# A change to a kernel

A Trainium2 kernel in raw Bass. Each change is traced through the code before it is run; then its result is given, and at the end why.

## The inputs

From the reference program:

~~~python
kernel_name = 'mk_vit_tower_d1_tok_img1024_r4_1e751f'
~~~

The reference program's inputs, by name, type and shape:

~~~text
x: float32 [2, 1, 1024, 256]
L0_tok_W1: float32 [256, 128]
L0_tok_b1: float32 [128]
L0_tok_W2: float32 [128, 1]
L0_tok_b2: float32 [1]
L0_attn_W_kv: float32 [256, 64]
L0_attn_g_kv: float32 [64]
L0_attn_W_kdec: float32 [64, 256]
L0_attn_W_vdec: float32 [64, 256]
L0_attn_W_q: float32 [256, 128]
L0_attn_W_qdec: float32 [128, 256]
L0_attn_W_krope: float32 [256, 512]
L0_attn_W_qrope: float32 [128, 512]
L0_attn_W_o: float32 [256, 256]
L0_ffn_gate_weight: float32 [8, 256]
L0_ffn_gate_up_proj: float32 [8, 512, 256]
L0_ffn_down_proj: float32 [8, 256, 256]
L0_ffn_similarity_matrix: float32 [8, 8]
~~~

## The kernel

This version passes the check below. Parts that the changes do not touch are left out, as marked.

~~~python
from contextlib import ExitStack
import concourse.bass as bass
from concourse import mybir
F32 = mybir.dt.float32
F32R = mybir.dt.float32r
BF16 = mybir.dt.bfloat16
ALU = mybir.AluOpType
ACT = mybir.ActivationFunctionType
AX = mybir.AxisListType
P = 128
B, T, D = 2, 1024, 256
TT = B * T // P
BT = T // P
DC = D // P
HEADS, CON, ROPE = 16, 16, 32
HD = CON + ROPE
J = 4
G = HEADS // J
KVR, QR = 64, 128
E, F = 8, 256
FC = F // P
TOKH = 128
W = 512
FULL = 256
NW = B * T // W
BIG = float(2 ** 100)
LOWEST = -3.0e38
class Chain:
    def __init__(self, eng, sem, base=0):
        self.eng, self.sem, self.base, self.n = eng, sem, base, 0
    def did(self, ins):
        self.n += 1
        ins.then_inc(self.sem, 1)
        return ins
    def settle(self):
        self.eng.wait_ge(self.sem, self.base + self.n)
def head_start(eng, *sems):
    for s in sems:
        eng.sem_inc(s, 1)
def three(pe, out, stat, mov, first=True, last=True):
    (sh, sl), (mh, ml) = stat, mov
    pe.matmul(out, sh, mh, start=first, stop=False)
    pe.matmul(out, sh, ml, start=False, stop=False)
    return pe.matmul(out, sl, mh, start=False, stop=last)
def prepare(nc, d, k):
    with ExitStack() as ctx:
        def sb(name, shape, dt=F32):
            return ctx.enter_context(nc.sbuf_tensor(name, shape, dt))
        def sem(name):
            return ctx.enter_context(nc.semaphore(name))
# ... lines 51 to 82 left out
        ps = [ctx.enter_context(nc.psum_tensor(f"pa{i}", [P, W], F32)) for i in range(8)]
# ... lines 84 to 88 left out
        xn_ready, turned, xn_turned = (sem(n) for n in ("xn_ready", "turned", "xn_turned"))
# ... lines 90 to 94 left out
        with nc.Block() as block:
            @block.sync
            def _(sp):
# ... lines 98 to 101 left out
                sp.dma_start(w2[:], d["W2"]).then_inc(tok_w_in, 16)
                sp.dma_start(b2[:], d["b2"].rearrange("(p a) -> p a", a=1).to_broadcast([P, 1])).then_inc(tok_w_in, 16)
                sp.dma_start(xin[:], d["x"].rearrange("(t p) e -> p t e", p=P)).then_inc(x_in, 16)
                sp.dma_start(wq[:], d["W_q"].rearrange("(c p) r -> p c r", p=P)).then_inc(low_w_in, 16)
                sp.dma_start(wkv[:], d["W_kv"].rearrange("(c p) r -> p c r", p=P)).then_inc(low_w_in, 16)
                sp.dma_start(gkv[:], d["g_kv"].rearrange("(a r) -> a r", a=1).to_broadcast([P, KVR])).then_inc(low_w_in, 16)
                sp.dma_start(wkr[:], d["W_krope"].rearrange("(c p) n -> p c n", p=P)).then_inc(dec_w_in, 16)
                sp.dma_start(wqx[:, :, 0:J * ROPE], d["W_qrope"].rearrange("p (g n) -> p g n", g=G)).then_inc(dec_w_in, 16)
                sp.dma_start(wqx[:, :, J * ROPE:J * HD], d["W_qdec"].rearrange("p (g n) -> p g n", g=G)).then_inc(dec_w_in, 16)
                for r in range(2):
                    rows = slice(r * KVR, (r + 1) * KVR)
                    sp.dma_start(wkx[rows, :, 0:J * CON], d["W_kdec"].rearrange("p (g n) -> p g n", g=G)).then_inc(dec_w_in, 16)
                    sp.dma_start(wkx[rows, :, J * CON:], d["W_vdec"].rearrange("p (g n) -> p g n", g=G)).then_inc(dec_w_in, 16)
                sp.dma_start(k["cos"][:], d["cos"].rearrange("(t p) r -> p t r", p=P)).then_inc(tab_in, 16)
                sp.dma_start(k["sin"][:], d["sin"].rearrange("(t p) r -> p t r", p=P)).then_inc(tab_in, 16)
                sp.wait_ge(tab_in, 32)
            @block.gpsimd
            def _(pool):
# ... lines 120 to 130 left out
                                            base=0, pattern=[[1, P]], channel_multiplier=-1))
                step.did(pool.memset(lowrow[0:KVR, :], 0.0))
                step.settle()
                pool.tensor_copy(k["ident_b"][:], k["ident"][:])
                pool.tensor_copy(k["mask_qk"][:], mask1[:])
                pool.tensor_copy(k["mask_kq"][:], mask2[:]).then_inc(const_ready, 1)
                step.did(pool.memset(k["vst"][:], 0.0))
                step.settle()
                step.did(pool.memset(k["vst"][:, :, :, :, CON:CON + 1], 1.0))
                step.settle()
            def energies(pe, n):
                pe.wait_ge(hid_ready, n + 1)
                for i in range(4):
                    t = 4 * n + i
                    last = pe.matmul(ps[2][:, t:t + 1], hid[:, n % 2, i * P:(i + 1) * P], w2[:], start=True, stop=True)
                last.then_inc(en_ps, 1)
            @block.tensor
            def _(pe):
# ... lines 149 to 161 left out
                for n in range(NW):
                    pe.wait_ge(xn_ready, 4 * n + 4)
                    for c in range(DC):
# ... lines 165 to 167 left out
                        for i in range(4):
                            last = pe.transpose(ps[4 + m % 4][:, i * P:(i + 1) * P],
                                                xn[:, 4 * n + i, c * P:(c + 1) * P], k["ident"][:])
                        last.then_inc(turned, 1)
                pe.wait_ge(low_w_in, 48)
                for n in range(NW):
# ... lines 174 to 194 left out
            def _(act):
# ... lines 196 to 201 left out
                act.wait_ge(diff_ready, 1)
                act.activation(ex[:], de[:], ACT.Exp).then_inc(exp_ready, 1)
                act.wait_ge(var_ready, 1)
                act.activation(sd[:], ve[:], ACT.Sqrt).then_inc(sd_ready, 1)
                for n in range(NW):
                    for c in range(DC):
                        m = n * DC + c
                        act.wait_ge(turned, m + 1)
                        act.activation(k["xn"][:, c, n * W:(n + 1) * W], ps[4 + m % 4][:], ACT.Copy).then_inc(xn_turned, 1)
                for n in range(NW):
# ... lines 212 to 225 left out
            def _(dve):
# ... lines 227 to 248 left out
                step.settle()
                dve.tensor_scalar(ve[:], mv[:, :, 1], 1e-5, None, ALU.add).then_inc(var_ready, 1)
                dve.wait_ge(sd_ready, 1)
                step.did(dve.reciprocal(rstd[:], sd[:]))
                step.settle()
                for t in range(TT):
                    dve.tensor_scalar(xn[:, t, :], k["h"][:, t, :], mv[:, t, 0:1], rstd[:, t:t + 1],
                                      ALU.subtract, ALU.mult).then_inc(xn_ready, 1)
                dve.wait_ge(kv_sq, 2)
                step.did(dve.tensor_reduce(kvr[:], kvsq[:], AX.X, ALU.add))
                step.settle()
                dve.tensor_scalar(kvm[:], kvr[:], 1.0 / KVR, 1e-6, ALU.mult, ALU.add).then_inc(kv_mean, 1)
                dve.wait_ge(kv_sd, 1)
                step.did(dve.reciprocal(kvr[:], kvs[:]))
# ... lines 263 to 273 left out
                for n in range(NW):
                    dve.wait_ge(kv_hi, n + 1)
                    dve.scalar_tensor_tensor(out=kvtmp(k, n), in0=kvhi[:, n % 2, :].bitcast(F32), scalar=lowrow[:, 0:1],
                                             in1=ps[4 + n][:], op0=ALU.mult, op1=ALU.add).then_inc(kv_split, 1)
def kvtmp(k, n):
    return k["kv"][:, n * W:(n + 1) * W]
def chunks():
    for t in range(BT):
        for ck in range(t // 4 + 1):
            yield t, ck, min(W, (t + 1) * P - ck * W)
def steps():
    for c in range(BT // 4):
        for kt in range(4 * c + 4):
            yield c, kt, max(0, kt - 4 * c) * P
CH = list(chunks())
ST = list(steps())
NC, NS = len(CH), len(ST)
RAWS = 4
PROBS = 4
TILES = ((0, 3), (3, 6), (6, 8), (8, 8))
def slot(tiles):
    turns, pieces, projections = {1: 0, 3: 1}, {u: (2 * u - 6, 2 * u - 5) for u in range(3, 9)}, (4, 7, 10)
    where = dict(zip(projections, range(*tiles)))
    for u in range(NS):
        if u == NS - 2:
            yield "M", 0
        yield "S", u
        if u in turns:
            yield "T", turns[u]
        for x in pieces.get(u, ()):
            yield "X", x
        if u in where:
            yield "P", where[u]
        if u:
            yield "V", u - 1
    yield "V", NS - 1
    yield "O", 0
def slots(g, last):
    for b in range(B):
        half = g * 2 + b
        final = last and b == B - 1
        for j in range(J):
            more = not (final and j == J - 1)
            tiles = (0, 0) if final else TILES[j]
            ev = [e for e in slot(tiles) if more or e[0] not in "TXM"]
            yield half * J + j, half, j, b, ev
def attention(nc, k):
    with ExitStack() as ctx:
        def sb(name, shape, dt=F32):
            return ctx.enter_context(nc.sbuf_tensor(name, shape, dt))
        def sem(name):
            return ctx.enter_context(nc.semaphore(name))
        SCALE = float(1.0 / (float(HD) ** 0.5))
# ... lines 327 to 329 left out
        kraw = sb("kraw", [P, 2, J, HD])
        qd = sb("qd", [P, 2, BT, J, 2, HD])
        khl = sb("khl", [P, 2, BT, J, 2, HD], F32R)
        prob = sb("prob", [P, PROBS, W])
        mx = sb("mx", [P, 2, BT])
        mcol = sb("mcol", [P, 2, BT, 2], F32R)
        osb = sb("osb", [P, 2 * P])
        rcp = sb("rcp", [P, BT])
        kst, qa, qb = k["kst"], k["qa"], k["qb"]
        xn, qc, kv, vst, att = (k[n] for n in ("xn", "qc", "kv", "vst", "att"))
        ident, ident_b, mask_qk, mask_kq = (k[n] for n in ("ident", "ident_b", "mask_qk", "mask_kq"))
        prep = [ctx.enter_context(nc.psum_tensor(f"prep{i}", [P, W], F32)) for i in range(2)]
        mxp = [ctx.enter_context(nc.psum_tensor(f"mxp{i}", [P, W], F32)) for i in range(2)]
        sc = [ctx.enter_context(nc.psum_tensor(f"sc{i}", [P, W], F32)) for i in range(2)]
        acc = ctx.enter_context(nc.psum_tensor("acc", [P, W], F32))
        otr = ctx.enter_context(nc.psum_tensor("otr", [P, W], F32))
        (proj_done, raw_ready, arr_ready, k_turned, q_turned, kst_ready, qa_ready, qb_ready, max_ps, max_taken,
# ... lines 347 to 351 left out
        def next_half(g, b):
            return (g, 1) if b == 0 else (g + 1, 0)
        with nc.Block() as block:
            @block.tensor
            def _(pe):
                def project(g, b, n, t, turned):
                    if t >= 2:
                        pe.wait_ge(raw_ready, n * BT + (t - 1))
                    if turned is not None:
                        pe.wait_ge(kst_ready, 1 + turned)
                        pe.wait_ge(qb_ready, 1 + turned)
                    out = prep[t % 2]
                    tok = slice((b * BT + t) * P, (b * BT + t + 1) * P)
                    cols = bass.ds(g * J * ROPE, J * ROPE)
                    for c in range(DC):
                        pe.matmul(out[:, 0:J * ROPE], xn[:, c, tok], k["wkr"][:, c, cols], start=(c == 0), stop=(c == DC - 1))
                    pe.matmul(out[:, J * ROPE:J * (ROPE + HD)], qc[:, tok], k["wqx"][:, bass.ds(g, 1), :], start=True, stop=True)
                    pe.matmul(out[:, J * (ROPE + HD):7 * J * CON], kv[:, tok].bitcast(F32), k["wkx"][:, bass.ds(g, 1), :],
                              start=True, stop=True).then_inc(proj_done, 1)
                def turn(hd, j, b, hh, projected):
                    pe.wait_ge(raw_ready, projected)
                    pe.wait_ge(kst_ready, 1 + hd * 2 + hh)
                    for i in range(4):
                        last = pe.transpose(prep[0][0:2 * HD, i * P:(i + 1) * P],
                                            khl[:, b, 4 * hh + i, j].rearrange("p a r -> p (a r)").bitcast(F32), ident[:])
                    last.then_inc(k_turned, 1)
                    pe.wait_ge(qb_ready, 1 + hd * 2 + hh)
                    for i in range(4):
                        last = pe.transpose(prep[1][0:2 * HD, i * P:(i + 1) * P],
                                            qd[:, b, 4 * hh + i, j].rearrange("p a r -> p (a r)"), ident[:])
                    last.then_inc(q_turned, 1)
                def maximum(hd, r, x):
                    t, ck, w = CH[x]
                    pe.wait_ge(kst_ready, 1 + hd * 2 + (1 + t // 4))
                    pe.wait_ge(qb_ready, 1 + hd * 2 + (1 + t // 4))
                    if x < 2:
                        pe.wait_ge((mrow_ready, mrow2_ready)[x], 1 + hd)
                    else:
                        pe.wait_ge(max_taken, 1 + hd * NC + (x - 1))
                    out = mxp[x % 2]
                    q = slice(t * P, (t + 1) * P)
                    diagonal = ck == t // 4
                    full = max(w, FULL)
                    keys = kst[0:2 * HD, r, ck * W:ck * W + full]
                    pe.matmul(out[:, 0:full], qa[0:2 * HD, r, q], keys, start=True, stop=False)
                    last = pe.matmul(out[:, 0:full], qb[0:2 * HD, r, q], keys, start=False, stop=not diagonal)
                    if diagonal:
                        last = pe.matmul(out[:, w - P:w], ident_b[:], mask_qk[:], start=False, stop=True)
                    last.then_inc(max_ps, 1)
                def turn_maxima(hd, r):
                    pe.wait_ge(mcol_ready, hd + 1)
                    for hh in range(2):
                        for i in range(4):
                            last = pe.transpose(mxp[hh][0:2, i * P:(i + 1) * P],
                                                mcol[:, r, 4 * hh + i, :].bitcast(F32), ident[:])
                        last.then_inc(m_turned, 1)
                def score(hd, r, u):
                    c, kt, lo = ST[u]
                    if kt == 0:
                        pe.wait_ge((mrow_ready, mrow2_ready)[c], 1 + hd + 1)
                    pe.wait_ge(exp_done, 1 + hd * NS + (u - 1) if u else 1 + hd * NS)
                    left = min(lo, W - FULL)
                    q = slice(c * W + left, (c + 1) * W)
                    key = slice(kt * P, (kt + 1) * P)
                    out = sc[u % 2]
                    diagonal = kt >= 4 * c
                    pe.matmul(out[:, left:W], kst[:, r, key], qa[:, r, q], start=True, stop=False)
                    last = pe.matmul(out[:, left:W], kst[0:2 * HD, r, key], qb[0:2 * HD, r, q], start=False, stop=not diagonal)
                    if diagonal:
                        last = pe.matmul(out[:, lo:lo + P], ident_b[:], mask_kq[:], start=False, stop=True)
                    last.then_inc(score_ps, 1)
                def values(hd, j, b, u):
                    c, kt, lo = ST[u]
                    pe.wait_ge(exp_done, 1 + hd * NS + (u + 1))
                    if u == 0:
                        pe.wait_ge(o_taken, 1 + hd)
                    for i in range(lo // P, 4):
                        last = pe.matmul(acc[32 * i:32 * i + 32, c * P:(c + 1) * P], vst[:, b, kt, j, :],
                                         prob[:, u % PROBS, i * P:(i + 1) * P], start=(kt == 0), stop=(kt == 4 * c + i))
                    last.then_inc(av_done, 1)
                def turn_output(hd):
                    pe.wait_ge(o_taken, 1 + hd + 1)
                    pe.wait_ge(att_ready, 1 + hd)
                    for c in range(2):
                        last = pe.transpose(otr[:, c * P:(c + 1) * P], osb[:, c * P:(c + 1) * P], ident[:])
                    last.then_inc(o_turned, 1)
                def group(g, last):
                    for hd, half, j, b, events in slots(g, last):
                        ng, nb = next_half(g, b)
                        nj, tb = (j + 1, b) if j < J - 1 else (0, nb)
                        before = 0 if last and b == B - 1 else TILES[j][0]
                        for what, i in events:
                            if what == "S":
                                score(hd, j % 2, i)
                            elif what == "V":
                                values(hd, j, b, i)
                            elif what == "T":
                                if j == J - 1 and i == 0:
                                    pe.wait_ge(arr_ready, 1 + half * BT + 2 * BT)
                                turn(hd + 1, nj, tb, i, half * BT + (BT + before))
                            elif what == "X":
                                maximum(hd + 1, nj % 2, i)
                            elif what == "M":
                                turn_maxima(hd + 1, nj % 2)
                            elif what == "P":
                                project(ng, nb, half + 1, i, hd * 2 + 4)
                            else:
                                turn_output(hd)
                head_start(pe, k_turned, q_turned, av_done, o_turned)
                for t in range(BT):
                    project(0, 0, 0, t, None)
                pe.wait_ge(arr_ready, 1 + BT)
                for hh in range(2):
                    turn(0, 0, 0, hh, BT)
                for x in range(NC):
                    maximum(0, 0, x)
                turn_maxima(0, 0)
                with pe.Fori(0, G - 1) as g:
                    group(g, False)
                group(G - 1, True)
            @block.scalar
            def _(act):
                def take_raw(n, t):
                    act.wait_ge(proj_done, n * BT + (t + 1))
                    if not (isinstance(n, int) and n * BT + t < RAWS):
                        act.wait_ge(arr_ready, 1 + n * BT + (t + 1 - RAWS))
                    act.activation(raw[:, t % RAWS, :], prep[t % 2][:, 0:7 * J * CON], ACT.Copy).then_inc(raw_ready, 1)
                def operands(hd, r, hh):
                    cols = slice(hh * W, (hh + 1) * W)
                    act.wait_ge(k_turned, 1 + hd * 2 + (hh + 1))
                    if not (isinstance(hd, int) and hd < 2):
                        act.wait_ge(av_done, 1 + hd * NS - NS)
                    act.activation(kst[0:2 * HD, r, cols], prep[0][0:2 * HD, :], ACT.Copy).then_inc(kst_ready, 1)
                    act.wait_ge(q_turned, 1 + hd * 2 + (hh + 1))
                    act.activation(qa[0:2 * HD, r, cols], prep[1][0:2 * HD, :], ACT.Copy).then_inc(qa_ready, 1)
                def max_rows(hd, r):
                    act.wait_ge(m_turned, hd * 2 + 1)
                    act.activation(qa[2 * HD:2 * HD + 2, r, 0:W], mxp[0][0:2, :], ACT.Copy).then_inc(mrow_ready, 1)
                def exponential(hd, u):
                    lo = ST[u][2]
                    act.wait_ge(score_ps, hd * NS + (u + 1))
                    if not (isinstance(hd, int) and hd * NS + u < PROBS):
                        act.wait_ge(av_done, 1 + hd * NS + (max(0, u + 1 - PROBS)))
                    act.activation(prob[:, u % PROBS, lo:W], sc[u % 2][:, lo:W], ACT.Exp, scale=SCALE).then_inc(exp_done, 1)
                def group(g, last):
                    for hd, half, j, b, events in slots(g, last):
                        for what, i in events:
                            if what == "S":
                                exponential(hd, i)
                            elif what == "T":
                                operands(hd + 1, (j + 1) % 2, i)
                            elif what == "M":
                                max_rows(hd + 1, (j + 1) % 2)
                            elif what == "P":
                                take_raw(half + 1, i)
                head_start(act, kst_ready, exp_done, mrow_ready)
                for t in range(BT):
                    take_raw(0, t)
                for hh in range(2):
                    operands(0, 0, hh)
                max_rows(0, 0)
                with act.Fori(0, G - 1) as g:
                    group(g, False)
                group(G - 1, True)
            @block.gpsimd
            def _(pool):
                def arrange(n, b):
                    PSTEP = 2 * BT
                    if not (isinstance(n, int) and n < 2):
                        pool.wait_ge(k_turned, 1 + n * (2 * J) - 2 * J)
                        pool.wait_ge(q_turned, 1 + n * (2 * J) - 2 * J)
                        pool.wait_ge(av_done, 1 + n * (NS * J) - NS * J)
                    for t in range(BT):
                        u, w = t % 2, t % RAWS
                        pool.wait_ge(raw_ready, n * BT + (t + 1))
                        rope = raw[:, w, 0:2 * J * ROPE].rearrange("p (h r) -> p h r", r=ROPE)
                        cos = k["cos"][:, t:t + 1, :].to_broadcast([P, 2 * J, ROPE])
                        pool.tensor_tensor(roc[:, u], rope, cos, ALU.mult)
# ... lines 530 to 538 left out
                        pool.tensor_copy(vst[:, b, t, :, 0:CON],
                                         raw[:, w, v0:].rearrange("p (h r) -> p h r", r=CON)).then_inc(pool_step, 1)
                        pool.wait_ge(pool_step, n * PSTEP + (2 * t + 1))
                        for r in range(2):
                            pool.tensor_tensor(qd[:, b, t, :, r, CON:HD], roc[:, u, J:2 * J], ros[:, u, J:2 * J], ALU.add)
                        pool.tensor_tensor(kraw[:, u, :, CON:HD], roc[:, u, 0:J], ros[:, u, 0:J], ALU.add)
                        pool.tensor_tensor(khl[:, b, t, :, 0, CON:HD], roc[:, u, 0:J], ros[:, u, 0:J],
                                           ALU.add).then_inc(pool_step, 1)
                        pool.wait_ge(pool_step, n * PSTEP + (2 * t + 2))
                        pool.tensor_tensor(khl[:, b, t, :, 1, :], kraw[:, u], khl[:, b, t, :, 0, :].bitcast(F32),
# ... lines 549 to 556 left out
            def _(dve):
                def low_queries(hd, r, hh):
                    cols = slice(hh * W, (hh + 1) * W)
                    dve.wait_ge(qa_ready, hd * 2 + (hh + 1))
                    dve.tensor_tensor(qb[0:2 * HD, r, cols], prep[1][0:2 * HD, :],
                                      qa[0:2 * HD, r, cols].bitcast(F32), ALU.subtract).then_inc(qb_ready, 1)
                def maximum(hd, x):
                    t, ck, w = CH[x]
                    dve.wait_ge(max_ps, hd * NC + (x + 1))
                    dve.tensor_reduce(k["pmax"][:, ck, t:t + 1], mxp[x % 2][:, 0:w], AX.X, ALU.max).then_inc(max_taken, 1)
                def maxima(hd, r):
                    dve.wait_ge(max_taken, 1 + hd * NC + NC)
                    dve.tensor_tensor(mx[:, r], k["pmax"][:, 0, :], k["pmax"][:, 1, :], ALU.max).then_inc(dve_step, 1)
                    dve.wait_ge(dve_step, hd * 2 + 1)
                    dve.tensor_scalar(mcol[:, r, :, 0], mx[:, r], -1.0, None, ALU.mult).then_inc(dve_step, 1)
                    dve.wait_ge(dve_step, hd * 2 + 2)
                    dve.scalar_tensor_tensor(out=mcol[:, r, :, 1], in0=mx[:, r], scalar=-1.0,
                                             in1=mcol[:, r, :, 0].bitcast(F32), op0=ALU.mult, op1=ALU.subtract).then_inc(mcol_ready, 1)
                def max_rows(hd, r):
                    dve.wait_ge(m_turned, hd * 2 + 2)
                    dve.tensor_copy(qa[2 * HD:2 * HD + 2, r, W:2 * W], mxp[1][0:2, :]).then_inc(mrow2_ready, 1)
                def group(g, last):
                    for hd, half, j, b, events in slots(g, last):
                        for what, i in events:
                            if what == "T":
                                low_queries(hd + 1, (j + 1) % 2, i)
                            elif what == "X":
                                maximum(hd + 1, i)
                            elif what == "M":
                                maxima(hd + 1, (j + 1) % 2)
                                max_rows(hd + 1, (j + 1) % 2)
                        dve.wait_ge(av_done, 1 + hd * NS + NS)
                        dve.wait_ge(o_turned, 1 + hd)
                        dve.tensor_copy(osb[:], acc[:, 0:2 * P]).then_inc(o_taken, 1)
                        dve.wait_ge(o_turned, 1 + hd + 1)
                        o = otr[:, 0:2 * P].rearrange("p (t r) -> p t r", t=BT)
                        dve.wait_ge(att_ready, 1 + hd)
                        dve.reciprocal(rcp[:], o[:, :, CON]).then_inc(o_step, 1)
                        dve.wait_ge(o_step, hd + 1)
                        dst = att[:, b * BT:(b + 1) * BT, bass.ds((g * J + j) * CON, CON)]
                        dve.tensor_tensor(dst, o[:, :, 0:CON],
                                          rcp[:].rearrange("p (t a) -> p t a", a=1).to_broadcast([P, BT, CON]),
                                          ALU.mult).then_inc(att_ready, 1)
                head_start(dve, qb_ready, max_taken, mrow2_ready, o_taken, att_ready)
                for hh in range(2):
                    low_queries(0, 0, hh)
                for x in range(NC):
                    maximum(0, x)
                maxima(0, 0)
                max_rows(0, 0)
# ... lines 607 to 609 left out
def experts(nc, d, k):
    with ExitStack() as ctx:
        def sb(name, shape, dt=F32):
            return ctx.enter_context(nc.sbuf_tensor(name, shape, dt))
        def sem(name):
            return ctx.enter_context(nc.semaphore(name))
        att, h, ident = k["att"], k["h"], k["ident"]
# ... lines 617 to 638 left out
        R = {n: sb("r_" + n, [P, TT, E]) for n in ("lg", "ex", "p", "eq", "cd", "f1", "f2", "p2", "wd", "cb")}
        S = {n: sb("s_" + n, [P, TT]) for n in ("mx", "sum", "r", "m1", "m2", "c", "w1", "w2", "t")}
        rank = sb("rank", [P, E])
        M = {n: sb("m_" + n, [P, E, E]) for n in ("sim", "ms", "eq", "cd", "map", "id", "t")}
        V = {n: sb("v_" + n, [P, E]) for n in ("pres", "prim", "neg", "bs", "c", "go", "stay")}
# ... lines 644 to 646 left out
        ps = [ctx.enter_context(nc.psum_tensor(f"pc{i}", [P, W], F32)) for i in range(8)]
# ... lines 648 to 655 left out
        with nc.Block() as block:
            @block.sync
            def _(sp):
                sp.dma_start(wo[:], d["W_o"].rearrange("(c p) n -> p c n", p=P)).then_inc(wo_in, 16)
                sp.dma_start(gw[:], d["gateT"].rearrange("(c p) e -> p c e", p=P)).then_inc(gw_in, 16)
                sp.dma_start(M["sim"][:].rearrange("p a b -> p (a b)"),
                             d["sim"].rearrange("a b -> (a b)").rearrange("(o n) -> o n", o=1).to_broadcast([P, E * E])).then_inc(gw_in, 16)
                with sp.Fori(0, E // 2) as e2:
                    for u in range(2):
                        e = e2 * 2 + u
                        sp.wait_ge(w_split, 1 + e2 * 2)
                        sp.dma_start(gu[:, u], d["guT"][bass.ds(e, 1)].rearrange("o (c p) f -> p (o c) f", p=P)).then_inc(ex_in[u], 16)
                        sp.dma_start(dn[:, u], d["dnT"][bass.ds(e, 1)].rearrange("o (c p) f -> p (o c) f", p=P)).then_inc(ex_in[u], 16)
                sp.wait_ge(acc_done, 1 + E * NW)
                sp.dma_start(d["out"].rearrange("(t p) e -> p t e", p=P), h[:]).then_inc(out_done, 16)
# ... lines 671 to 688 left out
            def _(pe):
# ... lines 690 to 721 left out
                pe.wait_ge(const2, 2)
                pe.matmul(ps[5][:, 0:E], ones[:], V["pres"][:], start=True, stop=True).then_inc(pres_ps, 1)
                pe.wait_ge(cb_ready, 1)
                pe.wait_ge(y_lo, NW * DC)
# ... lines 726 to 738 left out
                def down(e, u, n):
                    it = e * NW + n
                    r = n % 2
                    pe.wait_ge(hml_ready, it * FC + FC)
                    pe.wait_ge(acc_done, 1 + it)
                    for i in range(4):
                        tok = slice(i * P, (i + 1) * P)
                        for fc in range(FC):
                            last = three(pe, ps[4 + i][:, 0:D], (hmh[:, r, fc, tok], hml[:, r, fc, tok]),
                                         (dnh[:, u, fc, :], dnl[:, u, fc, :]), fc == 0, fc == FC - 1)
                        last.then_inc(dn_ps, 1)
                def pair(e2, first):
                    for u in range(2):
                        for n in range(NW):
                            e = e2 * 2 + u
                            up(e, u, n)
                            if n:
                                down(e, u, n - 1)
                            elif not (first and u == 0):
                                down(e - 1, 1 - u, NW - 1)
# ... lines 759 to 761 left out
                down(E - 1, 1, NW - 1)
            @block.scalar
            def _(act):
                def high_weights(e2, u, first):
                    act.wait_ge(ex_in[u], e2 * 32 + 32)
                    if not first:
                        act.wait_ge(dn_ps, 1 + e2 * (8 * NW) + (u - 1) * (4 * NW))
                        act.wait_ge(w_split, 1 + e2 * 2 + (u - 1))
                    act.activation(guh[:, u], gu[:, u], ACT.Copy)
                    act.activation(dnh[:, u], dn[:, u], ACT.Copy).then_inc(w_hi, 1)
                for n in range(NW):
                    for c in range(DC):
                        m = n * DC + c
# ... lines 775 to 786 left out
                act.wait_ge(lg_max, 1)
                act.activation(R["ex"][:], R["lg"][:], ACT.Exp).then_inc(ex_ready, 1)
                def pair(e2, first, more):
                    for u in range(2):
                        for n in range(NW):
# ... lines 792 to 809 left out
            def _(dve):
                step = Chain(dve, dve_step)
                def did(ins):
                    step.did(ins)
                    step.settle()
                for t in range(TT):
                    dve.wait_ge(o_ps, t + 1)
                    dve.tensor_tensor(h[:, t, :], h[:, t, :], ps[4 + t % 4][:, 0:D], ALU.add).then_inc(h_ready, 1)
                dve.wait_ge(h_ready, TT)
                for t in range(TT):
# ... lines 820 to 823 left out
                step.settle()
                dve.tensor_scalar(ve[:], mv[:, :, 1], 1e-5, None, ALU.add).then_inc(var_ready, 1)
                dve.wait_ge(sd_ready, 1)
                did(dve.reciprocal(rstd[:], sd[:]))
                dve.wait_ge(at_turned, NW * DC)
                for t in range(TT):
                    dve.tensor_scalar(xn[:, t, :], h[:, t, :], mv[:, t, 0:1], rstd[:, t:t + 1],
                                      ALU.subtract, ALU.mult).then_inc(xn_ready, 1)
                for n in range(NW):
                    for c in range(DC):
# ... lines 834 to 837 left out
                def wide(s):
                    return S[s][:].rearrange("p (t a) -> p t a", a=1).to_broadcast([P, TT, E])
                def each(v):
                    return v[:].rearrange("p (a e) -> p a e", a=1).to_broadcast([P, TT, E])
# ... lines 842 to 850 left out
                def largest(src, m, f):
                    did(dve.tensor_reduce(S[m][:], R[src][:], AX.X, ALU.max))
                    did(dve.tensor_tensor(R["eq"][:], R[src][:], wide(m), ALU.is_equal))
                    did(dve.tensor_tensor(R["cd"][:], R["eq"][:], each(iot), ALU.mult))
                    did(dve.tensor_reduce(S["c"][:], R["cd"][:], AX.X, ALU.max))
                    did(dve.tensor_tensor(R[f][:], each(iot), wide("c"), ALU.is_equal))
# ... lines 857 to 868 left out
                def over_i(v):
                    return v[:].rearrange("p (a e) -> p a e", a=1).to_broadcast([P, E, E])
                def over_j(v):
                    return v[:].rearrange("p (e a) -> p e a", a=1).to_broadcast([P, E, E])
# ... lines 873 to 891 left out
                step.settle()
                dve.tensor_reduce(R["cb"][:], prod[:], AX.X, ALU.add).then_inc(cb_ready, 1)
                dve.wait_ge(cb_ready, 1)
                head_start(dve, hm_ready, acc_done)
                def gated(it, r):
                    for fc in range(FC):
                        dve.wait_ge(sg_ready, it * FC + (fc + 1))
                        dve.tensor_tensor(hm[:, r, fc, :], sg[:, r, fc, :], ps[2 * fc + 1][:], ALU.mult).then_inc(hm_ready, 1)
                    for fc in range(FC):
                        dve.wait_ge(hmh_ready, it * FC + (fc + 1))
                        dve.tensor_tensor(hml[:, r, fc, :], hm[:, r, fc, :], hmh[:, r, fc, :].bitcast(F32), ALU.subtract).then_inc(hml_ready, 1)
                def add_down(it, e, n):
                    for i in range(4):
                        t = 4 * n + i
                        dve.wait_ge(dn_ps, it * 4 + (i + 1))
                        last = dve.scalar_tensor_tensor(out=h[:, t, :], in0=ps[4 + i][:, 0:D],
                                                        scalar=R["cb"][:, t, bass.ds(e, 1)], in1=h[:, t, :],
                                                        op0=ALU.mult, op1=ALU.add)
                    last.then_inc(acc_done, 1)
                def pair(e2, first):
                    for u in range(2):
                        for n in range(NW):
                            it = e2 * (2 * NW) + (u * NW + n)
                            gated(it, n % 2)
                            if n:
                                add_down(it - 1, e2 * 2 + u, n - 1)
                            elif not (first and u == 0):
                                add_down(it - 1, e2 * 2 + (u - 1), NW - 1)
# ... lines 920 to 923 left out
def tower(nc, d):
    with ExitStack() as ctx:
        def sb(name, shape, dt=F32):
            return ctx.enter_context(nc.sbuf_tensor(name, shape, dt))
        k = {
            "h": sb("h", [P, TT, D]),
            "cos": sb("cos", [P, BT, ROPE]), "sin": sb("sin", [P, BT, ROPE]),
            "ident": sb("ident", [P, P]), "ident_b": sb("ident_b", [P, P], BF16),
            "mask_qk": sb("mask_qk", [P, P], BF16), "mask_kq": sb("mask_kq", [P, P], BF16),
            "pmax": sb("pmax", [P, 2, BT]),
        }
        with ExitStack() as inner:
            def sbi(name, shape, dt=F32):
                return inner.enter_context(nc.sbuf_tensor(name, shape, dt))
            att = sb("att", [P, TT, D])
# ... lines 939 to 952 left out
_WEIGHTS = ['L0_tok_W1', 'L0_tok_b1', 'L0_tok_W2', 'L0_tok_b2', 'L0_attn_W_kv', 'L0_attn_g_kv', 'L0_attn_W_kdec',
            'L0_attn_W_vdec', 'L0_attn_W_q', 'L0_attn_W_qdec', 'L0_attn_W_krope', 'L0_attn_W_qrope', 'L0_attn_W_o']
def kernel(**inputs):
# ... lines 956 to 973 left out
    d = {n: nc.dram_tensor("in_" + n, a.shape, mybir.dt.from_np(a.dtype), kind="ExternalInput").ap()
         for n, a in arrays.items()}
    d["out"] = nc.dram_tensor("out_h", (B * T, D), F32, kind="ExternalOutput").ap()
# ... lines 977 to 980 left out
~~~

## The check

Each version is built for the chip and then run in the instruction-level simulator with its race detector on. The run must end, and the outputs must be finite and agree with the reference within bounds. A version can fail by a data race, a semaphore race, a deadlock, NaN or inf, wrong values, a read of memory that it has not written, or a refusal by the build. The simulator fills memory that was never written with NaN and refuses most reads of bytes that still belong to an earlier tile. The race detector takes semaphore waits and drains, with what follows from them, as order. Queue order serves between TensorE's matmuls and transposes, except in the row-tile case below; on another engine it does not order a compute instruction's write after an earlier compute instruction's read, whatever the distance. It also counts as data races, when nothing orders them, two engines on one PSUM bank and 32-partition quadrant, reads included; two matmuls from different row tiles of one tiling mode into one bank and quadrant; and two Pool instructions in which different Q7 cores both read or both write the same 16 partitions, the cores being counted from each operand's start partition. A wait on an engine's compute instruction covers its earlier compute instructions. Most reads of SBUF or PSUM bytes last written under another tensor's name are refused, padding included.

## Change 1, to the kernel above

~~~diff
--- before.py
+++ after.py
@@ -134,6 +134,10 @@
                 pool.tensor_copy(k["ident_b"][:], k["ident"][:])
                 pool.tensor_copy(k["mask_qk"][:], mask1[:])
                 pool.tensor_copy(k["mask_kq"][:], mask2[:]).then_inc(const_ready, 1)
+                step.did(pool.tensor_tensor(k["fold"][:], k["ident"][:, 0:32], k["ident"][:, 32:64], ALU.add))
+                for i in range(2, 4):
+                    step.settle()
+                    step.did(pool.tensor_tensor(k["fold"][:], k["fold"][:], k["ident"][:, 32 * i:32 * i + 32], ALU.add))
                 step.did(pool.memset(k["vst"][:], 0.0))
                 step.settle()
                 step.did(pool.memset(k["vst"][:, :, :, :, CON:CON + 1], 1.0))
@@ -289,25 +293,18 @@
 ST = list(steps())
 NC, NS = len(CH), len(ST)
 RAWS = 4
-PROBS = 4
+PROBS = 8
 TILES = ((0, 3), (3, 6), (6, 8), (8, 8))
 def slot(tiles):
-    turns, pieces, projections = {1: 0, 3: 1}, {u: (2 * u - 6, 2 * u - 5) for u in range(3, 9)}, (4, 7, 10)
-    where = dict(zip(projections, range(*tiles)))
-    for u in range(NS):
-        if u == NS - 2:
-            yield "M", 0
-        yield "S", u
-        if u in turns:
-            yield "T", turns[u]
-        for x in pieces.get(u, ()):
-            yield "X", x
-        if u in where:
-            yield "P", where[u]
-        if u:
-            yield "V", u - 1
-    yield "V", NS - 1
-    yield "O", 0
+    first, after = tiles
+    order = """S2 T0 S3 P0 S4 X0 X1 V0 T1 S5 X2 X3 S6 X4 P1 S7 X5 S8 X6 X7 S9 P2 X8 X9 S10 X10 X11
+               V1 S11 M0 V2 N0 N1 O0"""
+    for event in order.split():
+        what, i = event[0], int(event[1:])
+        if what != "P":
+            yield what, i
+        elif first + i < after:
+            yield what, first + i
 def slots(g, last):
     for b in range(B):
         half = g * 2 + b
@@ -315,7 +312,7 @@
         for j in range(J):
             more = not (final and j == J - 1)
             tiles = (0, 0) if final else TILES[j]
-            ev = [e for e in slot(tiles) if more or e[0] not in "TXM"]
+            ev = [e for e in slot(tiles) if more or e[0] not in "NTXM"]
             yield half * J + j, half, j, b, ev
 def attention(nc, k):
     with ExitStack() as ctx:
@@ -333,11 +330,11 @@
         prob = sb("prob", [P, PROBS, W])
         mx = sb("mx", [P, 2, BT])
         mcol = sb("mcol", [P, 2, BT, 2], F32R)
-        osb = sb("osb", [P, 2 * P])
+        osb = sb("osb", [P, 2, W])
         rcp = sb("rcp", [P, BT])
         kst, qa, qb = k["kst"], k["qa"], k["qb"]
         xn, qc, kv, vst, att = (k[n] for n in ("xn", "qc", "kv", "vst", "att"))
-        ident, ident_b, mask_qk, mask_kq = (k[n] for n in ("ident", "ident_b", "mask_qk", "mask_kq"))
+        ident, ident_b, mask_qk, mask_kq, fold = (k[n] for n in ("ident", "ident_b", "mask_qk", "mask_kq", "fold"))
         prep = [ctx.enter_context(nc.psum_tensor(f"prep{i}", [P, W], F32)) for i in range(2)]
         mxp = [ctx.enter_context(nc.psum_tensor(f"mxp{i}", [P, W], F32)) for i in range(2)]
         sc = [ctx.enter_context(nc.psum_tensor(f"sc{i}", [P, W], F32)) for i in range(2)]
@@ -409,7 +406,8 @@
                     c, kt, lo = ST[u]
                     if kt == 0:
                         pe.wait_ge((mrow_ready, mrow2_ready)[c], 1 + hd + 1)
-                    pe.wait_ge(exp_done, 1 + hd * NS + (u - 1) if u else 1 + hd * NS)
+                    if not (isinstance(hd, int) and hd * NS + u < 2):
+                        pe.wait_ge(exp_done, 1 + hd * NS + (u - 1))
                     left = min(lo, W - FULL)
                     q = slice(c * W + left, (c + 1) * W)
                     key = slice(kt * P, (kt + 1) * P)
@@ -420,20 +418,23 @@
                     if diagonal:
                         last = pe.matmul(out[:, lo:lo + P], ident_b[:], mask_kq[:], start=False, stop=True)
                     last.then_inc(score_ps, 1)
-                def values(hd, j, b, u):
-                    c, kt, lo = ST[u]
-                    pe.wait_ge(exp_done, 1 + hd * NS + (u + 1))
-                    if u == 0:
-                        pe.wait_ge(o_taken, 1 + hd)
-                    for i in range(lo // P, 4):
-                        last = pe.matmul(acc[32 * i:32 * i + 32, c * P:(c + 1) * P], vst[:, b, kt, j, :],
-                                         prob[:, u % PROBS, i * P:(i + 1) * P], start=(kt == 0), stop=(kt == 4 * c + i))
+                def values(hd, r, j, b, v):
+                    for i in range(4):
+                        c, kt, lo = ST[4 * v + i]
+                        if i == 0:
+                            pe.wait_ge(exp_done, 1 + hd * NS + (4 * v + 4))
+                            if v < 2:
+                                pe.wait_ge(o_taken, 1 + hd * 2 + v)
+                        last = pe.matmul(acc[32 * i:32 * i + 32, lo:W], vst[:, b, kt, j, :],
+                                         prob[:, (4 * r + 4 * v + i) % PROBS, lo:W], start=(v < 2), stop=(v != 1))
                     last.then_inc(av_done, 1)
                 def turn_output(hd):
-                    pe.wait_ge(o_taken, 1 + hd + 1)
+                    pe.wait_ge(o_taken, 1 + hd * 2 + 2)
                     pe.wait_ge(att_ready, 1 + hd)
-                    for c in range(2):
-                        last = pe.transpose(otr[:, c * P:(c + 1) * P], osb[:, c * P:(c + 1) * P], ident[:])
+                    for t in range(BT):
+                        rows = 32 * (t + 1) if t < 4 else P
+                        last = pe.matmul(otr[:, t * 32:(t + 1) * 32], osb[0:rows, t // 4, (t % 4) * P:(t % 4 + 1) * P],
+                                         fold[0:rows, :], start=True, stop=True)
                     last.then_inc(o_turned, 1)
                 def group(g, last):
                     for hd, half, j, b, events in slots(g, last):
@@ -444,7 +445,9 @@
                             if what == "S":
                                 score(hd, j % 2, i)
                             elif what == "V":
-                                values(hd, j, b, i)
+                                values(hd, j % 2, j, b, i)
+                            elif what == "N":
+                                score(hd + 1, nj % 2, i)
                             elif what == "T":
                                 if j == J - 1 and i == 0:
                                     pe.wait_ge(arr_ready, 1 + half * BT + 2 * BT)
@@ -466,6 +469,8 @@
                 for x in range(NC):
                     maximum(0, 0, x)
                 turn_maxima(0, 0)
+                for u in range(2):
+                    score(0, 0, u)
                 with pe.Fori(0, G - 1) as g:
                     group(g, False)
                 group(G - 1, True)
@@ -480,24 +485,26 @@
                     cols = slice(hh * W, (hh + 1) * W)
                     act.wait_ge(k_turned, 1 + hd * 2 + (hh + 1))
                     if not (isinstance(hd, int) and hd < 2):
-                        act.wait_ge(av_done, 1 + hd * NS - NS)
+                        act.wait_ge(av_done, 1 + hd * 3 - 3)
                     act.activation(kst[0:2 * HD, r, cols], prep[0][0:2 * HD, :], ACT.Copy).then_inc(kst_ready, 1)
                     act.wait_ge(q_turned, 1 + hd * 2 + (hh + 1))
                     act.activation(qa[0:2 * HD, r, cols], prep[1][0:2 * HD, :], ACT.Copy).then_inc(qa_ready, 1)
                 def max_rows(hd, r):
                     act.wait_ge(m_turned, hd * 2 + 1)
                     act.activation(qa[2 * HD:2 * HD + 2, r, 0:W], mxp[0][0:2, :], ACT.Copy).then_inc(mrow_ready, 1)
-                def exponential(hd, u):
+                def exponential(hd, r, u):
                     lo = ST[u][2]
                     act.wait_ge(score_ps, hd * NS + (u + 1))
-                    if not (isinstance(hd, int) and hd * NS + u < PROBS):
-                        act.wait_ge(av_done, 1 + hd * NS + (max(0, u + 1 - PROBS)))
-                    act.activation(prob[:, u % PROBS, lo:W], sc[u % 2][:, lo:W], ACT.Exp, scale=SCALE).then_inc(exp_done, 1)
+                    if u % 4 == 0 and not isinstance(hd, int) or u == 2:
+                        act.wait_ge(av_done, 1 + hd * 3 + max(0, u // 4 - 1))
+                    act.activation(prob[:, (4 * r + u) % PROBS, lo:W], sc[u % 2][:, lo:W], ACT.Exp, scale=SCALE).then_inc(exp_done, 1)
                 def group(g, last):
                     for hd, half, j, b, events in slots(g, last):
                         for what, i in events:
                             if what == "S":
-                                exponential(hd, i)
+                                exponential(hd, j % 2, i)
+                            elif what == "N":
+                                exponential(hd + 1, (j + 1) % 2, i)
                             elif what == "T":
                                 operands(hd + 1, (j + 1) % 2, i)
                             elif what == "M":
@@ -510,6 +517,8 @@
                 for hh in range(2):
                     operands(0, 0, hh)
                 max_rows(0, 0)
+                for u in range(2):
+                    exponential(0, 0, u)
                 with act.Fori(0, G - 1) as g:
                     group(g, False)
                 group(G - 1, True)
@@ -520,7 +529,7 @@
                     if not (isinstance(n, int) and n < 2):
                         pool.wait_ge(k_turned, 1 + n * (2 * J) - 2 * J)
                         pool.wait_ge(q_turned, 1 + n * (2 * J) - 2 * J)
-                        pool.wait_ge(av_done, 1 + n * (NS * J) - NS * J)
+                        pool.wait_ge(av_done, 1 + n * (3 * J) - 3 * J)
                     for t in range(BT):
                         u, w = t % 2, t % RAWS
                         pool.wait_ge(raw_ready, n * BT + (t + 1))
@@ -575,29 +584,37 @@
                 def max_rows(hd, r):
                     dve.wait_ge(m_turned, hd * 2 + 2)
                     dve.tensor_copy(qa[2 * HD:2 * HD + 2, r, W:2 * W], mxp[1][0:2, :]).then_inc(mrow2_ready, 1)
+                def take_output(hd, c):
+                    dve.wait_ge(av_done, 1 + hd * 3 + (c * 2 + 1))
+                    if c == 0:
+                        dve.wait_ge(o_turned, 1 + hd)
+                    dve.tensor_copy(osb[:, c, :], acc[:]).then_inc(o_taken, 1)
+                def divide(hd, g, j, b):
+                    dve.wait_ge(o_turned, 1 + hd + 1)
+                    o = otr[:, 0:BT * 32].rearrange("p (t r) -> p t r", t=BT)
+                    dve.wait_ge(att_ready, 1 + hd)
+                    dve.reciprocal(rcp[:], o[:, :, CON]).then_inc(o_step, 1)
+                    dve.wait_ge(o_step, hd + 1)
+                    dst = att[:, b * BT:(b + 1) * BT, bass.ds((g * J + j) * CON, CON)]
+                    dve.tensor_tensor(dst, o[:, :, 0:CON],
+                                      rcp[:].rearrange("p (t a) -> p t a", a=1).to_broadcast([P, BT, CON]),
+                                      ALU.mult).then_inc(att_ready, 1)
                 def group(g, last):
                     for hd, half, j, b, events in slots(g, last):
                         for what, i in events:
-                            if what == "T":
+                            if what == "V" and i != 1:
+                                take_output(hd, i // 2)
+                            elif what == "O":
+                                divide(hd, g, j, b)
+                            elif what == "T":
                                 low_queries(hd + 1, (j + 1) % 2, i)
                             elif what == "X":
                                 maximum(hd + 1, i)
                             elif what == "M":
                                 maxima(hd + 1, (j + 1) % 2)
                                 max_rows(hd + 1, (j + 1) % 2)
-                        dve.wait_ge(av_done, 1 + hd * NS + NS)
-                        dve.wait_ge(o_turned, 1 + hd)
-                        dve.tensor_copy(osb[:], acc[:, 0:2 * P]).then_inc(o_taken, 1)
-                        dve.wait_ge(o_turned, 1 + hd + 1)
-                        o = otr[:, 0:2 * P].rearrange("p (t r) -> p t r", t=BT)
-                        dve.wait_ge(att_ready, 1 + hd)
-                        dve.reciprocal(rcp[:], o[:, :, CON]).then_inc(o_step, 1)
-                        dve.wait_ge(o_step, hd + 1)
-                        dst = att[:, b * BT:(b + 1) * BT, bass.ds((g * J + j) * CON, CON)]
-                        dve.tensor_tensor(dst, o[:, :, 0:CON],
-                                          rcp[:].rearrange("p (t a) -> p t a", a=1).to_broadcast([P, BT, CON]),
-                                          ALU.mult).then_inc(att_ready, 1)
-                head_start(dve, qb_ready, max_taken, mrow2_ready, o_taken, att_ready)
+                dve.memset(acc[:], 0.0).then_inc(o_taken, 1)
+                head_start(dve, qb_ready, max_taken, mrow2_ready, att_ready)
                 for hh in range(2):
                     low_queries(0, 0, hh)
                 for x in range(NC):
@@ -765,7 +782,7 @@
                 def high_weights(e2, u, first):
                     act.wait_ge(ex_in[u], e2 * 32 + 32)
                     if not first:
-                        act.wait_ge(dn_ps, 1 + e2 * (8 * NW) + (u - 1) * (4 * NW))
+                        act.wait_ge(dn_ps, e2 * (8 * NW) + (u - 1) * (4 * NW))
                         act.wait_ge(w_split, 1 + e2 * 2 + (u - 1))
                     act.activation(guh[:, u], gu[:, u], ACT.Copy)
                     act.activation(dnh[:, u], dn[:, u], ACT.Copy).then_inc(w_hi, 1)
@@ -929,6 +946,7 @@
             "h": sb("h", [P, TT, D]),
             "cos": sb("cos", [P, BT, ROPE]), "sin": sb("sin", [P, BT, ROPE]),
             "ident": sb("ident", [P, P]), "ident_b": sb("ident_b", [P, P], BF16),
+            "fold": sb("fold", [P, 32]),
             "mask_qk": sb("mask_qk", [P, P], BF16), "mask_kq": sb("mask_kq", [P, P], BF16),
             "pmax": sb("pmax", [P, 2, BT]),
         }
~~~

### Trace

1. The diff, in order.
   - prepare, Pool: `k["fold"]` is built from `k["ident"]`.
   - `PROBS` becomes 8. `slot` becomes a fixed order with S, T, P, X, V, M, N, O. `slots` also filters N.
   - `osb` becomes [P, 2, W], and `fold` is unpacked.
   - `score`: the wait on `exp_done` is skipped for the first two. `values` works in groups of four, each in its own quadrant of `acc`. `turn_output` uses matmuls with `fold`.
   - PE group: V takes new arguments, N is added, and the prologue scores two steps.
   - ACT: `av_done` counts 3 per head, prob slots become `(4 * r + u) % PROBS`, and N and prologue exponentials are added.
   - Pool: the `av_done` factor becomes 3.
   - DVE: `take_output` and `divide` are added, with a memset of `acc` in place of the head start of `o_taken`.
   - experts: the `dn_ps` wait is lowered by one.
   - tower: `fold` [P, 32] is allocated.

2. Fold. `step.did(pool.tensor_tensor(k["fold"][:], k["ident"][:, 0:32], k["ident"][:, 32:64], ALU.add))` comes after the settle that precedes the copy of `ident`. Each in-place add is preceded by `step.settle()`, and the last is covered by the settle after the `vst` memset. All operands start at partition 0, so each core keeps to its own partitions. The result is fold[p, c] = 1 where p % 32 == c. The allocation in `k` is made in `tower` and is 128 bytes per partition. This hunk holds.

3. Constants. ST has 4 steps for c=0 (kt 0..3, lo 0, 128, 256, 384) and 8 for c=1 (kt 0..7, lo 0,0,0,0,0,128,256,384), so NS = 12. V0 covers steps 0..3, V1 covers 4..7 and V2 covers 8..11, which is 3 increments of `av_done` per head and matches the new factors.

4. acc. Does a stale strip get used? V0 writes strip i only from column 128i. `turn_output` takes `rows = 32 * (t + 1) if t < 4 else P`, so t=0 reads rows 0:32 and t=1 rows 0:64, exactly the strips that V0 wrote. For t ≥ 4, V1 wrote every strip over 0:W and V2 adds from lo. The copy `osb[:, c, :] <- acc[:]` also reads unwritten parts, but `dve.memset(acc[:], 0.0)` has filled them under the same name. Every `start=True` is alone in its quadrant, so no open sum loses its bits: the Trainium skill's PSUM page gives the zero region as bank × written quadrants.

5. o_taken. The memset gives 1. Head 0 V0 waits for 1, V1 for 2 (take c=0), head 1 V0 for 3 (take c=1), and `turn_output(0)` for 3. The counts fit.

6. prob slots. Step q = 12·hd + u uses q % 8, since 12·hd mod 8 = 4·(hd % 2). Reuse of q−8 needs the V group two back. In the last group `hd` is an int, so the waits for u = 4 and 8 vanish. Is that a race? S8 follows V0 on the PE queue, and ACT waits for `score_ps` of S8; a wait on that engine's instruction covers its earlier ones. S4 and N0 likewise follow V2 of the head before. The dropped waits are redundant.

7. sc banks. Score q waits for `exp_done` ≥ 1 + q − 1, meaning that exp q−2 is done. Only q = 0 and 1 skip it, where nothing was read yet.

8. The new order against the PE waits that the diff leaves alone. The order begins `S2 T0 S3 P0 S4 X0 X1 V0 T1 S5`. In the old order T came at u = 1 and 3, and P at 4, 7 and 10, so every P followed both Ts. Now P0 lies between T0 and T1. Do the counts in `project` still allow this?
   The call is `project(ng, nb, half + 1, i, hd * 2 + 4)`, and inside it are `pe.wait_ge(kst_ready, 1 + turned)` and `pe.wait_ge(qb_ready, 1 + turned)`.
   The only increments of `kst_ready` are ACT's head start and one for each `operands`.

9. By hand for hd = 0, g = 0, j = 0, tiles (0, 3), so P0 does yield tile 0:
   - head start: `kst_ready` = 1.
   - prologue `operands(0, 0, 0)` and `(0, 0, 1)`: 3.
   - event T0, `operands(1, 1, 0)`: 4.
   - event P0 on PE waits for `kst_ready` ≥ 1 + (0·2 + 4) = 5.
   The fifth comes from `operands(1, 1, 1)`, the ACT side of T1. It begins with `act.wait_ge(k_turned, 1 + hd * 2 + (hh + 1))`, here 1 + 2 + 2 = 5. `k_turned` stands at 1 + 2 + 1 = 4 after T0. Its fifth increment is in `turn(1, ...)` for T1, which stands on the PE queue after P0.
   PE is stopped at P0 and cannot issue T1. `qb_ready` has the same gap: DVE reaches 1 + 2 + 1 = 4 and P0 wants 5.

10. Can another engine release it? ACT runs S2, T0, S3, then P0 as `take_raw`, waiting for `proj_done`, which only the stopped projection gives. DVE runs T0, then X0 as `maximum`, waiting for `max_ps` from a matmul behind P0. Pool waits for `raw_ready` of the next half. Nobody else increments `kst_ready` or `qb_ready`. The cycle closes on every schedule.

11. Does PE reach P0 at all? The prologue scores 0 and 1 wait for `mrow_ready` ≥ 2, which `max_rows(0, 0)` gives. S2 needs `exp_done` ≥ 2, given by the prologue exponential 0. Exponential 2 needs `av_done` ≥ 1, the head start. T0 waits for `raw_ready` ≥ 8 and `kst_ready` ≥ 3, both met. S3 needs exponential 1. So P0 is reached. Parts of `arrange` are left out, but the prologue up to here matches the passing order.

12. A related place: T1 waits for `raw_ready` ≥ half·BT + BT + before, which ignores the tile that P0 has just put in `prep[0]`. That would leave the bank's read by ACT uncovered by this wait, but T1 is never issued.

13. experts. `add_down` waits for `dn_ps` ≥ it·4 + (i+1) with no extra one, so `dn_ps` has no head start. For e2 = 1, u = 0 the new value is 32 − 16 = 16, all the downs of expert 0, which is what reuse of slot 0 needs. This holds.

14. Weighing. No data race appears among the instructions issued before the stop: the `acc` memset, the fold and the early scores are ordered. The circular wait at the first P0 of head 0 is certain and comes first; the weak T1 wait lies behind it. The forecast is a deadlock, PE waiting in `project` for `kst_ready` 5 with 4 reached.

Verdict before the run: it deadlocks (chance of passing: 3 in 100).

### Result

The version deadlocked.

~~~text
DeadlockException: Deadlock detected!
simulate(): machine quiescent with 14 timeline(s) still parked — deadlock:
  Core 0: ACT waits for PE, PE waits for ACT.
  The program has branches, so an instruction said to be still to come may never run.
  Core 0: ACT is stuck at I-20130 (FusedRegOps, just before kernel.py:483): proj_done (Sem130) is 8 and must be >= 9. PE I-691 (Matmult, kernel.py:366) would add 1, but comes 8 instructions after I-19507, where PE is stuck; 2
~~~

## Trying a fix

Steps 9 and 10 found this. ACT's `proj_done` 8 counts the prologue projections; the missing ninth is P0's, behind PE's stop in `project`. The message is cut before PE's semaphore. P0 must follow T1; that also closes step 12's `prep[0]` gap, which lowering the wait would leave.

~~~diff
--- before.py
+++ after.py
@@ -298,5 +298,5 @@
 def slot(tiles):
     first, after = tiles
-    order = """S2 T0 S3 P0 S4 X0 X1 V0 T1 S5 X2 X3 S6 X4 P1 S7 X5 S8 X6 X7 S9 P2 X8 X9 S10 X10 X11
+    order = """S2 T0 S3 S4 X0 X1 V0 T1 S5 P0 X2 X3 S6 X4 P1 S7 X5 S8 X6 X7 S9 P2 X8 X9 S10 X10 X11
                V1 S11 M0 V2 N0 N1 O0"""
     for event in order.split():
~~~

PE issues T1 before P0, so `kst_ready` and `qb_ready` reach 5 without the projection. ACT's exponential for S5 needs only PE's S5, issued before P0. T1 again follows only tiles counted by its `raw_ready` wait. No count or buffer changes. The risk is a fault in the grouped values, prob slots or `fold` that the early stop hid; the recounted waits agree, so a pass is likely. Chance of passing: 86 in 100.

The patched version passed the check.

The run confirms that with `P0` behind `T1` and `S5` the kernel ends with right values and no race; it was not run on a chip. This cures the fault: the wait for 5 stands and its increments no longer depend on `P0`. It gives up the change's early `P0` between the turns. Keeping that place would need a lower count in `project` and a higher one in `turn`. The `dn_ps` hunk was not tested alone.

## Why change 1 failed

The rule comes from the code: a wait may not require an increment that depends on a later instruction of the waiting queue. Before the change the constant `hd * 2 + 4` was safe, because projections at 4, 7 and 10 followed both turns at 1 and 3. A chip would hang too. The Trainium skill's page on debugging hangs names unsatisfiable semaphore waits as a cause.

The trace in hindsight. Steps 8 to 10 decided it and hold. Step 11 has one false detail: "The prologue scores 0 and 1 wait for `mrow_ready` ≥ 2". Only score 0 does, since score 1 has kt = 1; nothing turns on it. Step 12's second fault follows from the code and was not run: `T1` would wait for `raw_ready` ≥ 8 while ACT's read of `P0`'s tile is the ninth. In the patched version no projection stands between the turns, so that wait is enough again. Step 6 called the dropped `av_done` waits redundant; the patched version still leaves them out and passed, which agrees with it. Step 10's word on Pool leans on the partly unseen `arrange`.

To carry over. When a change reorders the events of a software-pipelined queue, recompute each wait whose count was a constant for the old order, and check that the increments it asks for do not depend on instructions now behind it. Check the opposite error too: a count that no longer covers a reader of a shared bank, such as `prep`.
